# A change to a kernel

A Trainium2 kernel in raw Bass. Each change is traced through the code before it is run; then its result is given, and at the end why.

## The inputs

The reference program's inputs, by name, type and shape:

~~~text
x: float32 [16, 128, 128]
ctx_1024: float32 [16, 128, 128]
mask_BxS2_bf1: bool [16, 128]
L0_xattn_W_Q: float32 [128, 128]
L0_xattn_W_K: float32 [128, 128]
L0_xattn_W_V: float32 [128, 128]
L0_xattn_W_O: float32 [128, 128]
L0_ffn_rhs: float32 [128, 128]
L1_xattn_Wq: float32 [128, 128]
L1_xattn_bq: float32 [128]
L1_xattn_Wk: float32 [128, 128]
L1_xattn_bk: float32 [128]
L1_xattn_Wv: float32 [128, 128]
L1_xattn_bv: float32 [128]
L1_xattn_Wo: float32 [128, 128]
L1_xattn_bo: float32 [128]
L1_ffn_router_w: float32 [128, 8]
L1_ffn_w_gate: float32 [8, 128, 64]
L1_ffn_w_up: float32 [8, 128, 64]
L1_ffn_w_down: float32 [8, 64, 128]
L1_ffn_ws_gate: float32 [128, 128]
L1_ffn_ws_up: float32 [128, 128]
L1_ffn_ws_down: float32 [128, 128]
~~~

## The kernel

This version passes the check below. Parts that the changes do not touch are left out, as marked.

~~~python
from contextlib import ExitStack
import numpy as np
import concourse.bass as bass
from concourse import mybir
F32 = mybir.dt.float32
F32R = mybir.dt.float32r
BF16 = mybir.dt.bfloat16
U8 = mybir.dt.uint8
ALU = mybir.AluOpType
ACT = mybir.ActivationFunctionType
AX = mybir.AxisListType
B, S, D = 16, 128, 128
GB = 4
# ... lines 14 to 17 left out
NE, FE, FS = 8, 64, 128
NC = NE * FE // 128
# ... lines 20 to 25 left out
PACK = [("ident", 128), ("wq0", 128), ("wk0", 128), ("wv01", 256), ("mask0", 4), ("mask1", 4),
        ("bq1", 1), ("bk1", 1), ("bv1", 1), ("wo0", 128), ("rhsT", 128), ("wq1", 128), ("wk1", 128), ("wo1", 128),
        ("bo1", 128), ("maskM", 4), ("tri", 64), ("rowM", GB * 4),
# ... lines 29 to 38 left out
BANK_USES = {
# ... lines 40 to 47 left out
BANK_OF = {use: bank for bank, uses in BANK_USES.items() for use in uses}
def upto(g, use):
    uses = BANK_USES[BANK_OF[use]]
# ... lines 51 to 56 left out
def build(nc, x_d, ctx_d, mask_d, pack_d, out_d):
    with ExitStack() as stack:
# ... lines 59 to 63 left out
        def const(name):
            return pack[:, COL[name][0]:COL[name][1]]
        ident, mask0, mask1, maskM = const("ident"), const("mask0"), const("mask1"), const("maskM")
        down = const("down").rearrange("p (c d) -> p c d", c=NB)
# ... lines 68 to 70 left out
        routerH, routerL = sb("routerH", [128, NE], F32R), sb("routerL", [128, NE], F32R)
# ... lines 72 to 130 left out
        tke, tkp, rank, Wt = (sb(n, [128, GB, NE]) for n in ("tke", "tkp", "rank", "Wt"))
        ge, gt, gmix = (sb(n, [128, GB, NE, NE]) for n in ("ge", "gt", "gmix"))
# ... lines 133 to 136 left out
        bank = {"A0": psA[:, 0:512], "A1": psA[:, 512:1024]}
        for n in ("C0", "C1", "C2", "C3", "D", "O"):
            bank[n] = stack.enter_context(nc.psum_tensor("ps" + n, [128, 512], F32))[:, :]
# ... lines 140 to 149 left out
        ln = [{n: sem(f"ln{i}_{n}") for n in ("stats", "mv", "var", "rstd", "shift", "out")} for i in range(4)]
# ... lines 151 to 161 left out
        tks = {n: sem("tk_" + n) for n in ("max", "exp", "sum", "rec", "p", "gt", "ge", "mix", "max2", "rank", "w")}
# ... lines 163 to 176 left out
        def has_next(g):
            return not (isinstance(g, int) and g == NG - 1)
        @block.sync
        def _(sp):
# ... lines 181 to 208 left out
            def queries_in(g, b):
                if b == 0:
                    sp.wait_ge(q_written, 48 * g + 48)
                if b >= 2:
                    use = f"s{4 * b - 5}"
                    sp.wait_ge(full[BANK_OF[use]], upto(g, use))
# ... lines 215 to 224 left out
            for i, end in enumerate(SPLITS):
                sp.dma_start(pack[:, at:end], pack_d[:, at:end]).then_inc(s_pack[i], 16)
                at = end
# ... lines 228 to 230 left out
            def stage_a(g):
                keys_out(g)
                if has_next(g):
                    load_ctx(g + 1)
                keys_in(g)
                if has_next(g):
# ... lines 237 to 247 left out
                queries_in(m, 3)
                store(m)
            skewed(sp, stage_a, both, stage_c)
            sp.wait_ge(s_out, 16 * NG + 1)
        @block.gpsimd
        def _(pool):
            p = nc.gpsimd
            p.memset(nhalf[:], -0.5).then_inc(zeroed, 1)
            def zeros():
                p.memset(ones[:], 1.0).then_inc(cst["ones"], 1)
                for t in (Kg0, Vm0, VS1, negM1, MX, lgs, Wx, Qg1, QS1):
                    a = t[:]
                    p.memset(a.bitcast(F32) if a.dtype == F32R else a, 0.0).then_inc(zeroed, 1)
                p.memset(y3[:], 0.0).then_inc(s_out, 1)
            def rstd(i, g):
                pool.wait_ge(ln[i]["var"], g + 1)
                p.tensor_tensor(lnrs[i][:], lnve[i][:], nhalf[:], ALU.pow).then_inc(ln[i]["rstd"], 1)
            def masks(g):
                pool.wait_ge(mk["row"], g + 1)
                wait(pool, mk["fill"], g * GB)
                p.tensor_tensor(omk[:], ones[:].unsqueeze(1).to_broadcast([128, GB, 128]), mrow[:], ALU.subtract)
                p.tensor_tensor(mdiag[:], mrow[:], ident.unsqueeze(1).to_broadcast([128, GB, 128]),
                                ALU.mult).then_inc(mk["diag"], 1)
            def headsum(g, b):
                n = GB * g + b
                pool.wait_ge(exp0, n + 1)
                e = E0[b % 2]
                if b >= 2 or not first_group(g):
                    pool.wait_ge(hrec_ready, n - 1)
                p.tensor_tensor(hs[:, 0:4], e[:, 0:4], e[:, 4:8], ALU.add).then_inc(hs_step, 1)
                pool.wait_ge(hs_step, 2 * n + 1)
                p.tensor_tensor(hs[:, 4:6], hs[:, 0:2], hs[:, 2:4], ALU.add).then_inc(hs_step, 1)
                pool.wait_ge(hs_step, 2 * n + 2)
                p.tensor_tensor(hsum[b % 2][:], hs[:, 4], hs[:, 5], ALU.add).then_inc(hsum_ready, 1)
            def bias_residual(g):
                pool.wait_ge(x2_ready, g + 1)
                pool.wait_ge(cst["cb"], 1)
# ... lines 285 to 294 stand in the diff
                zeros()
                pool.wait_ge(s_pack[0], 16)
                pool.wait_ge(s_pack[1], 16)
                pool.wait_ge(s_pack[2], 16)
                pool.wait_ge(zeroed, 10)
                pool.wait_ge(cst["ones"], 1)
                masks(g)
                for b in range(GB):
                    headsum(g, b)
                rstd(1, g)
                rstd(2, g)
                bias_residual(g)
                rstd(0, g + 1)
            def both(g):
                masks(g)
                for b in range(GB):
# ... lines 311 to 324 stand in the diff
            a = nc.scalar
            def wfull(use, g):
                act.wait_ge(full[BANK_OF[use]], upto(g, use))
            def normalize(i, src, g):
                act.wait_ge(ln[i]["shift"], g + 1)
                if i == 0:
                    wait(act, full["A1"], prev(g, "lnT2"))
                elif i == 1:
                    wait(act, q_int, g)
                elif i == 2:
                    act.wait_ge(full["A0"], upto(g, "lnT0"))
                for b in range(GB):
                    ins = a.activation(lnx[i][:, b], src[:, b], ACT.Identity, bias=lnnm[i][:, b:b + 1],
                                       scale=lnrs[i][:, b:b + 1])
                ins.then_inc(ln[i]["out"], 1)
            def prev(g, use):
                return 0 if first_group(g) else upto(g - 1, use)
            def a1_ln(g):
                act.wait_ge(s_x, 16 * g + 16)
                normalize(0, xin, g)
            def a1_t(g):
                wfull("lnT0", g)
                a.copy(lnT0[:], bank["A0"]).then_inc(drained["A0"], 1)
                wfull("ctxT", g)
                a.copy(ctxT[:], bank["A1"]).then_inc(drained["A1"], 1)
            def a1_q(g):
                wfull("Q0", g)
                wait(act, biased0, GB * g)
                for j in range(4):
                    ins = a.activation(Qm0[:, j], bank["A0"], ACT.Copy, scale=mask0[:, j:j + 1])
                ins.then_inc(drained["A0"], 1)
            def a1_v(g):
                wfull("V0", g)
                wait(act, av0, GB * g)
                dst = bass.AP(tensor=Vm0[:].tensor, offset=0, ap=[[GB * H0 * 32, 128], [64, GB * 4], [48, 2], [1, DH0]])
                a.copy(dst, bank["A0"].rearrange("p (n j d) -> p n j d", j=2, d=DH0)).then_inc(drained["A0"], 1)
            def a2_exp(g, b):
                n = GB * g + b
                act.wait_ge(biased0, n + 1)
                if b >= 2 or not first_group(g):
                    act.wait_ge(av0, n - 1)
                a.activation(E0[b % 2][:].rearrange("p h q -> p (h q)"), psA[:, :], ACT.Exp, scale=0.25).then_inc(exp0, 1)
# ... lines 367 to 374 left out
            def a3_k1(g):
                wfull("K1", g)
                wait(act, k_written, 48 * g)
                a.activation(Kh1[:], bank["A1"], ACT.Identity, bias=const("bk1")).then_inc(kh1_ready, 1)
# ... lines 379 to 394 left out
            def a3_q1(g):
# ... lines 396 to 398 left out
                a.activation(Qh1[:], bank["A0"], ACT.Identity, bias=const("bq1")).then_inc(qh1_ready, 1)
            def c1_exp(m, u):
                use = f"s{u}"
                wfull(use, m)
                if u == 8:
                    act.wait_ge(av_even, 2 * m + 1)
                elif u == 12:
                    act.wait_ge(full["C3"], upto(m, "AV01"))
                a.activation(E1[u // 4 % 2][:, u % 4].rearrange("p j q -> p (j q)"), bank[BANK_OF[use]], ACT.Exp,
                             scale=SCALE1).then_inc(drained[BANK_OF[use]], 1)
            def c1_out(m, half):
                use = ("AV01", "AV23")[half]
                wfull(use, m)
                a.copy(OU[:, 2 * half:2 * half + 2].rearrange("p b w q -> p (b w q)"),
                       bank[BANK_OF[use]]).then_inc(drained[BANK_OF[use]], 1)
# ... lines 414 to 421 left out
            def c2_router(m):
                wfull("lg", m)
                a.copy(lgs[0:NE, :], bank["C1"][0:NE, :]).then_inc(drained["C1"], 1)
            def c2_exp(m):
                act.wait_ge(drained["C2"], upto(m, "lgT"))
                a.activation(tke[:], tke[:], ACT.Exp).then_inc(tks["exp"], 1)
            def c2_w(m):
                wfull("WtT", m)
                a.copy(Wx[0:NE, :], bank["D"][0:NE, :]).then_inc(wxh_ready, 1)
            def c2_silu(m, i):
                wfull(f"G{i}", m)
                if i >= 2:
                    last = "U0" if i == 2 else f"W{i - 3}"
                    act.wait_ge(drained[BANK_OF[last]], upto(m, last))
                a.activation(sg[i % 2][:], bank[BANK_OF[f"G{i}"]], ACT.Silu).then_inc(drained[BANK_OF[f"G{i}"]], 1)
            act.wait_ge(s_pack[0], 16)
            a.copy(identr[:], ident).then_inc(cst["act"], 1)
            def late_constants():
                act.wait_ge(s_pack[1], 16)
                act.wait_ge(s_pack[2], 16)
                act.wait_ge(s_pack[3], 16)
                a.copy(routerH[:], const("router"))
                a.copy(guH[:].rearrange("p k c f -> p (k c f)"), raw_gu)
                a.copy(rowM[:], const("rowM"))
                a.copy(selW[:].rearrange("p c k -> p (c k)"), raw_sel).then_inc(cst["whi"], 1)
            def stage_a(g):
                a1_ln(g)
                a1_t(g)
                a1_q(g)
                act.wait_ge(zeroed, 10)
                a1_v(g)
                for b in range(GB):
                    a2_exp(g, b)
                    if b == 0:
                        late_constants()
                a3_ctx(g)
                a3_o0(g)
                a3_k1(g)
                a3_km(g)
                a3_v1(g)
                normalize(1, x1, g)
                normalize(2, x2, g)
                a3_t2(g)
                a3_q1(g)
                a1_ln(g + 1)
            def both(g):
                m = g - 1
# ... lines 469 to 482 stand in the diff
                c2_oT(m)
                a3_k1(g)
                a3_km(g)
                a3_v1(g)
                c2_ln(m)
                normalize(1, x1, g)
                c2_t(m)
                c2_router(m)
                c2_exp(m)
                c2_silu(m, 0)
                c2_silu(m, 1)
                c2_w(m)
                normalize(2, x2, g)
                c2_silu(m, 2)
# ... lines 497 to 505 stand in the diff
                    if u == 11:
                        c1_out(m, 0)
                c1_out(m, 1)
                c2_oT(m)
                c2_ln(m)
                c2_t(m)
                c2_router(m)
                c2_exp(m)
                c2_silu(m, 0)
                c2_silu(m, 1)
                c2_w(m)
                for i in range(2, NB):
                    c2_silu(m, i)
            skewed(act, stage_a, both, stage_c)
        @block.vector
        def _(dve):
            v = nc.vector
            def wfull(use, g):
                dve.wait_ge(full[BANK_OF[use]], upto(g, use))
            def stats(i, src, g):
                for b in range(GB):
                    ins = v.bn_stats(lnst[i][:, b], src[:, b])
                ins.then_inc(ln[i]["stats"], 1)
                dve.wait_ge(ln[i]["stats"], g + 1)
                v.memset(pause[:], 0.0)
                for b in range(GB):
                    ins = v.bn_aggr(lnmv[i][:, b], lnst[i][:, b])
                ins.then_inc(ln[i]["mv"], 1)
                dve.wait_ge(ln[i]["mv"], g + 1)
                v.tensor_scalar(lnve[i][:], lnmv[i][:, :, 1], EPS, None, ALU.add).then_inc(ln[i]["var"], 1)
            def shift(i, g):
                dve.wait_ge(ln[i]["rstd"], g + 1)
                v.scalar_tensor_tensor(out=lnnm[i][:], in0=lnmv[i][:, :, 0], scalar=-1.0, in1=lnrs[i][:],
                                       op0=ALU.mult, op1=ALU.mult).then_inc(ln[i]["shift"], 1)
            def a1_mask(g):
                dve.wait_ge(s_mk, 16 * g + 16)
                wait(dve, mk["diag"], g)
# ... lines 543 to 548 left out
            def a2_max(g, b):
                dve.wait_ge(scored0, GB * g + b + 1)
                v.tensor_reduce(negM0[:], psA[:, :].rearrange("p (h q) -> p q h", h=H0), AX.X, ALU.max,
                                negate=True).then_inc(m0_ready, 1)
            def a2_norm(g, b):
                n = GB * g + b
                dve.wait_ge(hsum_ready, n + 1)
                if b >= 2 or not first_group(g):
                    dve.wait_ge(attn0, n - 1)
                v.reciprocal(hrec[b % 2][:], hsum[b % 2][:]).then_inc(hrec_ready, 1)
                dve.wait_ge(hrec_ready, n + 1)
                e = E0[b % 2]
                v.tensor_tensor(e[:], e[:], hrec[b % 2][:].unsqueeze(1).to_broadcast([128, H0, S]), ALU.mult).then_inc(attn0, 1)
            def a3_fill(g):
# ... lines 563 to 569 left out
                for b in range(GB):
                    v.scalar_tensor_tensor(out=fill[:, b], in0=omk[:, b], scalar=mfill4[:, b:b + 1], in1=mdiag[:, b],
                                           op0=ALU.mult, op1=ALU.add).then_inc(mk["fill"], 1)
            def a3_sums(g):
                if not first_group(g):
                    dve.wait_ge(full["D"], upto(g - 1, "AV23"))
                dst = bass.AP(tensor=VS1[:].tensor, offset=32, ap=[[GB * H1 * 64, 128], [H1 * 64, GB], [256, 4], [65, 4]])
                src = mkeep4[:].unsqueeze(2).unsqueeze(3).to_broadcast([128, GB, 4, 4])
                v.tensor_copy(dst, src).then_inc(ones1_ready, 1)
            def a3_k1(g):
                dve.wait_ge(kh1_ready, g + 1)
                wait(dve, k_written, 48 * g)
                v.scalar_tensor_tensor(out=Kl1[:], in0=bank["A1"], scalar=const("bk1"), in1=Kh1[:].bitcast(F32),
                                       op0=ALU.add, op1=ALU.subtract).then_inc(drained["A1"], 1)
            def a3_x1(g):
                wfull("O0p", g)
                v.tensor_tensor(x1[:], bank3("A0"), xin[:], ALU.add).then_inc(drained["A0"], 1)
# ... lines 587 to 589 left out
            def a3_quant(g):
# ... lines 591 to 593 left out
                v.tensor_scalar(lscale[:], amax[:], 1e-12, INV127, ALU.max, ALU.mult).then_inc(q_scale, 1)
                dve.wait_ge(q_scale, g + 1)
                v.reciprocal(lrec[:], lscale[:]).then_inc(q_rec, 1)
                dve.wait_ge(q_rec, g + 1)
                for b in range(GB):
                    ins = v.tensor_scalar(qz[:, b], lnx[1][:, b], lrec[:, b:b + 1], MAGIC, ALU.mult, ALU.add)
                ins.then_inc(q_int, 1)
            def a3_qT(g):
                wfull("qT", g)
                v.tensor_scalar(qT[:], bank["A1"], -MAGIC, None, ALU.add).then_inc(drained["A1"], 1)
            def a3_x2(g):
                wfull("qmm", g)
                for b in range(GB):
                    ins = v.scalar_tensor_tensor(out=qres[:, b], in0=bank3("A0")[:, b], scalar=lscale[:, b:b + 1],
                                                 in1=rscale[:], op0=ALU.mult, op1=ALU.mult)
                ins.then_inc(drained["A0"], 1)
                dve.wait_ge(drained["A0"], upto(g, "qmm"))
                wait(dve, xb_ready, g)
                v.tensor_tensor(x2[:], x1[:], qres[:], ALU.add).then_inc(x2_ready, 1)
                dve.wait_ge(x2_ready, g + 1)
                stats(2, x2, g)
            def a3_q1(g):
                dve.wait_ge(qh1_ready, g + 1)
                wait(dve, q_written, 48 * g)
                v.scalar_tensor_tensor(out=Ql1[:], in0=bank["A0"], scalar=const("bq1"), in1=Qh1[:].bitcast(F32),
                                       op0=ALU.add, op1=ALU.subtract).then_inc(drained["A0"], 1)
            def b_max(m, u):
                use = f"max{u}"
                wfull(use, m)
                v.tensor_reduce(negM1[:, 4 * u:4 * u + 4], bank[BANK_OF[use]].rearrange("p (j k) -> p j k", j=4), AX.X,
                                ALU.max, negate=True).then_inc(drained[BANK_OF[use]], 1)
            def b_mx(m):
                wfull("MT", m)
                src = bank["D"][0:64, 0:128].unsqueeze(1).to_broadcast([64, 4, 128])
                v.tensor_tensor(MX[0:64], src, maskM[0:64].unsqueeze(2).to_broadcast([64, 4, 128]),
                                ALU.mult).then_inc(drained["D"], 1)
            def c2_rec(m):
                for half in range(2):
                    use = f"TO{half}"
# ... lines 633 to 641 stand in the diff
                                    Rq[:, half].unsqueeze(3).to_broadcast([128, 8, 4, DH1]),
                                    ALU.mult).then_inc(drained[BANK_OF[use]], 1)
            def c2_x3(m):
                wfull("O1p", m)
                dve.wait_ge(xb_ready, m + 1)
                v.tensor_tensor(x3[:], bank3("C3"), xb[:], ALU.add).then_inc(drained["C3"], 1)
                dve.wait_ge(drained["C3"], upto(m, "O1p"))
                stats(3, x3, m)
            def c2_t(m):
                dve.wait_ge(t3h_ready, m + 1)
                v.tensor_tensor(T3l[:], bank["C0"], T3h[:].bitcast(F32), ALU.subtract).then_inc(drained["C0"], 1)
            def c2_soft(m):
                wfull("lgT", m)
                lg = bank3("C2")[:, :, 0:NE]
                v.tensor_reduce(tk["nmax"][:], lg, AX.X, ALU.max, negate=True).then_inc(tks["max"], 1)
                dve.wait_ge(tks["max"], m + 1)
                v.tensor_tensor(tke[:], lg, tk["nmax"][:].unsqueeze(2).to_broadcast([128, GB, NE]), ALU.add)\
                    .then_inc(drained["C2"], 1)
            def c2_topk(m):
                dve.wait_ge(tks["exp"], m + 1)
                v.tensor_reduce(tk["sum"][:], tke[:], AX.X, ALU.add).then_inc(tks["sum"], 1)
                dve.wait_ge(tks["sum"], m + 1)
                v.reciprocal(tk["rec"][:], tk["sum"][:]).then_inc(tks["rec"], 1)
                dve.wait_ge(tks["rec"], m + 1)
                v.tensor_tensor(tkp[:], tke[:], tk["rec"][:].unsqueeze(2).to_broadcast([128, GB, NE]), ALU.mult)\
                    .then_inc(tks["p"], 1)
                dve.wait_ge(tks["p"], m + 1)
                pj = tkp[:].unsqueeze(2).to_broadcast([128, GB, NE, NE])
                pi = tkp[:].unsqueeze(3).to_broadcast([128, GB, NE, NE])
# ... lines 671 to 676 stand in the diff
                v.tensor_reduce(rank[:], gt[:], AX.X, ALU.add).then_inc(tks["rank"], 1)
                dve.wait_ge(tks["rank"], m + 1)
                v.scalar_tensor_tensor(out=Wt[:], in0=rank[:], scalar=TOPK - 0.5, in1=tkp[:], op0=ALU.is_lt,
                                       op1=ALU.mult).then_inc(tks["w"], 1)
            def c2_w(m):
                dve.wait_ge(wxh_ready, m + 1)
                v.tensor_tensor(Wx[32:32 + NE, :], bank["D"][0:NE, :], Wx[0:NE, :].bitcast(F32),
                                ALU.subtract).then_inc(drained["D"], 1)
            def c2_hidden(m, i):
                n = NB * m + i
                bG, bU = BANK_OF[f"G{i}"], BANK_OF[f"U{i}"]
                dve.wait_ge(drained[bG], upto(m, f"G{i}"))
                wfull(f"U{i}", m)
                if i == 0:
                    v.tensor_tensor(hid[0][:], sg[0][:], bank[bU], ALU.mult).then_inc(drained[bU], 1)
                    return
                v.tensor_tensor(sg[i % 2][:], sg[i % 2][:], bank[bU], ALU.mult).then_inc(drained[bU], 1)
                wfull(f"W{i - 1}", m)
                dve.wait_ge(drained[bU], upto(m, f"U{i}"))
                if i >= 2:
                    dve.wait_ge(down_done, n - 1)
                v.tensor_tensor(hid[i % 2][:], sg[i % 2][:], bank["D"], ALU.mult).then_inc(drained["D"], 1)
            def c2_out(m):
                dve.wait_ge(down_done, NB * m + NB)
                dve.wait_ge(s_out, 16 * m + 1)
                v.tensor_tensor(y3[:], bank3("O"), x3[:], ALU.add).then_inc(y_drained, 1)
            def setup():
                dve.wait_ge(s_mask, 16)
                v.tensor_copy(mf[:], m8[:]).then_inc(cst["mf"], 1)
                dve.wait_ge(cst["psT"], 1)
                v.tensor_copy(mcol[:], bank["C0"][:, 0:B]).then_inc(cst["mcol"], 1)
                dve.wait_ge(cst["psN"], 1)
                dve.wait_ge(cst["mcol"], 1)
                v.tensor_scalar(mtmp[:, 0], bank["C1"][:, 0:B], 1.0, None, ALU.max).then_inc(cst["mtmp"], 1)
                v.tensor_scalar(mtmp[:, 2], bank["C1"][:, 0:B], 0.5, None, ALU.is_lt).then_inc(cst["mtmp"], 1)
                dve.wait_ge(cst["mtmp"], 2)
                v.reciprocal(mtmp[:, 1], mtmp[:, 0]).then_inc(cst["mtmp"], 1)
                v.tensor_tensor(mkeep[:], mcol[:], mtmp[:, 2], ALU.add).then_inc(cst["masks"], 1)
                dve.wait_ge(cst["mtmp"], 3)
                v.tensor_tensor(mfill[:], mcol[:], mtmp[:, 1], ALU.mult).then_inc(cst["masks"], 1)
                dve.wait_ge(cst["masks"], 2)
            def setup2():
                dve.wait_ge(s_pack[1], 16)
                v.tensor_reduce(rtmp[:, 0:1], const("rhsT"), AX.X, ALU.max, apply_absolute_value=True).then_inc(cst["rq"], 1)
                dve.wait_ge(cst["rq"], 1)
                v.tensor_scalar(rtmp[:, 1:2], rtmp[:, 0:1], 1e-12, INV127, ALU.max, ALU.mult).then_inc(cst["rq"], 1)
# ... lines 723 to 725 left out
                v.tensor_scalar(rq[:, 0], const("rhsT"), rtmp[:, 2:3], MAGIC, ALU.mult, ALU.add).then_inc(cst["rq"], 1)
                v.tensor_copy(rq[:, 1], rtmp[:, 1:2].to_broadcast([128, 128])).then_inc(cst["rq"], 1)
                v.tensor_copy(y3[:, 0], const("bv1").to_broadcast([128, 128])).then_inc(cst["rq"], 1)
# ... lines 729 to 731 left out
                v.tensor_tensor(cb1[:], bank["C2"][:, 256:384], const("bo1"), ALU.add).then_inc(cst["cb"], 1)
            def setup3():
                dve.wait_ge(s_pack[2], 16)
                dve.wait_ge(cst["whi"], 1)
                v.tensor_tensor(routerL[:], const("router"), routerH[:].bitcast(F32), ALU.subtract)
                dve.wait_ge(s_pack[3], 16)
                v.tensor_tensor(guL[:].rearrange("p k c f -> p (k c f)"), raw_gu,
                                guH[:].rearrange("p k c f -> p (k c f)").bitcast(F32), ALU.subtract).then_inc(cst["wlo"], 1)
            def a1_stats(g):
                dve.wait_ge(s_x, 16 * g + 16)
                stats(0, xin, g)
            def stage_a(g):
                a1_stats(g)
                dve.wait_ge(s_pack[0], 16)
                setup()
                shift(0, g)
                a1_mask(g)
                dve.wait_ge(zeroed, 10)
                a1_k(g)
                a3_fill(g)
                a3_sums(g)
                a2_max(g, 0)
                setup2()
                for b in range(1, GB):
                    a2_max(g, b)
                    a2_norm(g, b - 1)
                a2_norm(g, GB - 1)
                a3_k1(g)
                a3_x1(g)
                a3_stats1(g)
                setup3()
                shift(1, g)
                a3_quant(g)
                a3_qT(g)
                a3_x2(g)
                shift(2, g)
                a3_q1(g)
                a1_stats(g + 1)
                shift(0, g + 1)
# ... lines 771 to 817 stand in the diff
                for u in range(16):
                    b_max(m, u)
                b_mx(m)
                c2_rec(m)
                c2_x3(m)
                shift(3, m)
                c2_t(m)
                c2_soft(m)
                c2_topk(m)
                c2_keep(m)
                c2_hidden(m, 0)
                c2_w(m)
                for i in range(1, NB):
                    c2_hidden(m, i)
                c2_out(m)
            skewed(dve, stage_a, both, stage_c)
        @block.tensor
        def _(pe):
            t = nc.tensor
            def claim(use, g):
                bk = BANK_OF[use]
                if bk in ("A0", "A1") or BANK_USES[bk].index(use) > 0:
                    wait(pe, drained[bk], upto(g, use) - 1)
                return bank[bk]
            def done(ins, use):
                ins.then_inc(full[BANK_OF[use]], 1)
            def wdrained(use, g):
                pe.wait_ge(drained[BANK_OF[use]], upto(g, use))
            def turn(use, src, g):
                ps = claim(use, g)
                for b in range(GB):
                    ins = t.transpose(ps[:, 128 * b:128 * b + 128], src[:, b], ident)
                done(ins, use)
            def project(use, w, xT, g):
                ps = claim(use, g)
                done(t.matmul(ps, w, xT, start=True, stop=True), use)
            def a1(g):
# ... lines 855 to 858 left out
            def a1_p(g):
                wdrained("lnT0", g)
                project("Q0", const("wq0"), lnT0[:], g)
                wdrained("ctxT", g)
                project("K0", const("wk0"), ctxT[:], g)
            def a1_v(g):
                ps = claim("V0", g)
                for b in range(GB):
                    ins = t.matmul(ps[:, 128 * b:128 * b + 128], ctxT[:, 128 * b:128 * b + 128], const("wv01")[:, 0:128],
                                   start=True, stop=True)
                done(ins, "V0")
            def a2_scores(g, b):
                n = GB * g + b
                if b == 0:
                    pe.wait_ge(drained["A0"], upto(g, "V0"))
                    pe.wait_ge(drained["A1"], upto(g, "K0"))
                else:
                    pe.wait_ge(exp0, n)
                cols = slice(128 * b, 128 * b + 128)
                for k in range(2):
                    ins = t.matmul(psA[:, 512 * k:512 * k + 512], Kg0[:, k, cols], Qm0[:, :, cols], start=True, stop=True)
                ins.then_inc(scored0, 1)
            def a2_bias(g, b):
                n = GB * g + b
                pe.wait_ge(m0_ready, n + 1)
                mv = negM0[:].unsqueeze(1).to_broadcast([128, 4, S])
                for k in range(2):
                    ins = t.matmul(psA[:, 512 * k:512 * k + 512], identr[:], mv, start=False, stop=True,
                                   skip_group_check=True)
                ins.then_inc(biased0, 1)
            def a2_av(g, b):
                n = GB * g + b
                pe.wait_ge(attn0, n + 1)
                if b == 0:
                    wait(pe, o0_drained, g)
                cols = slice(128 * b, 128 * b + 128)
                for j in range(2):
                    for p in range(4):
                        ins = t.matmul(bank["O"][32 * p:32 * p + 32, cols], Vm0[:, b, 2 * p + j, :], E0[b % 2][:, 2 * p + j, :],
                                       start=(j == 0), stop=(j == 1), tile_position=(0, 32 * p))
                ins.then_inc(av0, 1)
# ... lines 900 to 906 left out
            def a3_k1(g):
                wdrained("cfT", g)
                project("K1", const("wk1"), cfT[:], g)
            def a3_v1(g):
                ps = claim("V1", g)
                for b in range(GB):
                    ins = t.matmul(ps[:, 128 * b:128 * b + 128], ctxT[:, 128 * b:128 * b + 128],
                                   const("wv01")[:, 128:256], start=True, stop=True)
                done(ins, "V1")
            def a3_o0(g):
                pe.wait_ge(o0_drained, g + 1)
                ps = claim("O0p", g)
                for b in range(GB):
                    ins = t.matmul(ps[:, 128 * b:128 * b + 128], O0T[:, 128 * b:128 * b + 128], const("wo0"),
# ... lines 921 to 934 left out
            def a3_q1(g):
                wdrained("lnT2", g)
                project("Q1", const("wq1"), lnT2[:], g)
            def b_scores(m, u):
                b, G = divmod(u, 4)
                cols = slice(128 * b, 128 * b + 128)
                if u == 0:
                    pe.wait_ge(qg1_dma, 64 * m + 64)
                    pe.wait_ge(km1_ready, 4 * m + 4)
                ps = claim(f"max{u}", m)
                done(t.matmul(ps, Qg1[:, G, cols], Km1[:, :, cols], start=True, stop=True), f"max{u}")
# ... lines 946 to 950 left out
            def c1_scores(m, u):
                b, G = divmod(u, 4)
                cols = slice(128 * b, 128 * b + 128)
                if u == 0:
                    pe.wait_ge(ks1_dma, 16 * m + 16)
                    wdrained("MT", m)
                if G == 0:
                    pe.wait_ge(qs1_dma[b % 2], 128 * m + 64 * (b // 2) + 64)
                ps = claim(f"s{u}", m)
                t.matmul(ps, KS1[:, G, cols], QS1[:, b % 2, G].rearrange("r j q -> r (j q)"), start=True, stop=False)
                done(t.matmul(ps, rowM[:, u:u + 1].to_broadcast([128, 128]), MX[:].rearrange("p j q -> p (j q)"), start=False, stop=True), f"s{u}")
            def c1_av(m, b):
                for u in range(4 * b + 1, 4 * b + 4):
                    wdrained(f"s{u}", m)
                use = ("AV01", "AV23")[b // 2]
                if b == 0:
                    pe.wait_ge(ones1_ready, m + 1)
                    wdrained("V1", m)
                if b % 2 == 0:
                    claim(use, m)
                for w in range(2):
                    cols = slice(256 * (b % 2) + 128 * w, 256 * (b % 2) + 128 * w + 128)
                    for j in range(4):
                        for k in range(2):
                            G = 2 * w + k
                            ins = t.matmul(bank[BANK_OF[use]][64 * k:64 * k + 64, cols], VS1[:, b, 4 * G + j, :],
                                           E1[b % 2][:, G, j, :], start=(j == 0), stop=(j == 3), tile_position=(0, 64 * k))
                if b % 2:
                    done(ins, use)
                else:
                    ins.then_inc(av_even, 1)
            def c2_back(m, half):
                wdrained(("AV01", "AV23")[half], m)
                use = f"TO{half}"
                ps = claim(use, m)
                for n in range(4):
                    ins = t.transpose(ps[:, 128 * n:128 * n + 128], OU[:, 2 * half + n // 2, n % 2], ident)
# ... lines 988 to 992 left out
            def c2_o(m):
                wdrained("OT", m)
                ps = claim("O1p", m)
                for b in range(GB):
                    ins = t.matmul(ps[:, 128 * b:128 * b + 128], O1T[:, 128 * b:128 * b + 128], const("wo1"),
# ... lines 998 to 1006 left out
            def c2_router(m):
                wdrained("T3", m)
                ps = claim("lg", m)
                done(split_product(ps[0:NE, :], routerH[:], routerL[:]), "lg")
# ... lines 1011 to 1016 left out
            def c2_wT(m):
                pe.wait_ge(tks["w"], m + 1)
                ps = claim("WtT", m)
                for b in range(GB):
                    ins = t.transpose(ps[0:NE, 128 * b:128 * b + 128], Wt[:, b], ident)
# ... lines 1022 to 1028 left out
            def c2_w(m, i):
                if i == 1:
                    wdrained("WtT", m)
                ps = claim(f"W{i - 1}", m)
                done(t.matmul(ps, selW[:, i - 1], Wx[:], start=True, stop=True), f"W{i - 1}")
# ... lines 1034 to 1048 left out
                pe.wait_ge(cst["mcol"], 1)
                pe.wait_ge(cst["ones"], 1)
                t.matmul(bank["C1"][:, 0:B], ones[:], mcol[:], start=True, stop=True).then_inc(cst["psN"], 1)
            def setup2():
                pe.wait_ge(cst["rq"], 6)
                t.transpose(bank["C2"][:, 0:128], rq[:, 0], ident)
                t.transpose(bank["C2"][:, 128:256], rq[:, 1], ident)
                t.matmul(bank["C2"][:, 256:384], y3[:, 0], const("wo1"), start=True, stop=True).then_inc(cst["psR"], 1)
            def stage_a(g):
                setup()
                a1(g)
                a1_p(g)
                a1_v(g)
                pe.wait_ge(cst["act"], 1)
                for b in range(GB):
                    a2_scores(g, b)
                    if b == 1:
                        setup2()
                    if b > 1:
                        a2_av(g, b - 2)
                    a2_bias(g, b)
                a2_av(g, GB - 2)
                a3_ctx(g)
                a2_av(g, GB - 1)
                pe.wait_ge(s_pack[1], 16)
                a3_k1(g)
                a3_o0(g)
                a3_v1(g)
                a3_qT(g)
                a3_qmm(g)
                a3_t2(g)
                a3_q1(g)
                pe.wait_ge(cst["wlo"], 1)
            def c2_blocks(m, i):
                c2_w(m, i)
                if i + 1 < NB:
                    c2_gate(m, i + 1)
                    c2_up(m, i + 1)
# ... lines 1087 to 1117 stand in the diff
                c2_back(m, 1)
                a2_av(g, GB - 1)
                a3_k1(g)
                c2_oT(m)
                a3_o0(g)
                c2_o(m)
                a3_v1(g)
                c2_t(m)
                c2_router(m)
                c2_gate(m, 0)
                c2_lgT(m)
                a3_qT(g)
                c2_gate(m, 1)
                c2_up(m, 0)
                a3_qmm(g)
                c2_up(m, 1)
                c2_wT(m)
                c2_down(m, 0)
                c2_blocks(m, 1)
                a3_t2(g)
                c2_blocks(m, 2)
                a3_q1(g)
                c2_blocks(m, 3)
                c2_blocks(m, 4)
            def stage_c(m):
                for u in range(16):
                    b_scores(m, u)
                b_turn(m)
                for b in range(GB):
                    for u in range(4):
                        c1_scores(m, 4 * b + u)
                    if b > 0:
                        c1_av(m, b - 1)
                c2_back(m, 0)
                c1_av(m, GB - 1)
                c2_back(m, 1)
                c2_oT(m)
                c2_o(m)
# ... lines 1156 to 1168 left out
def kernel(x, ctx_1024, mask_BxS2_bf1, L0_xattn_W_Q, L0_xattn_W_K, L0_xattn_W_V, L0_xattn_W_O, L0_ffn_rhs,
# ... lines 1170 to 1175 left out
    def experts_in(w, ws):
        return np.concatenate([arr(w).transpose(1, 0, 2).reshape(D, NE * FE), arr(ws)], axis=1)
# ... lines 1178 to 1181 left out
    e8 = np.arange(NE)
    f = np.float32
    parts = {
# ... lines 1185 to 1193 left out
        "tri": np.broadcast_to((e8[None, :] < e8[:, None]).astype(f).reshape(1, NE * NE), (128, NE * NE)),
# ... lines 1195 to 1213 left out
~~~

## The check

Each version is built for the chip and then run in the instruction-level simulator with its race detector on. The run must end, and the outputs must be finite and agree with the reference within bounds. A version can fail by a data race, a semaphore race, a deadlock, NaN or inf, wrong values, a read of memory that it has not written, or a refusal by the build. The simulator fills memory that was never written with NaN and refuses most reads of bytes that still belong to an earlier tile.

## Change 1, to the kernel above

~~~diff
--- before.py
+++ after.py
@@ -285,10 +285,6 @@
                 if not first_group(g):
                     pool.wait_ge(drained["C3"], upto(g - 1, "O1p"))
                 p.tensor_tensor(xb[:], x2[:], cb1[:].unsqueeze(1).to_broadcast([128, GB, D]), ALU.add).then_inc(xb_ready, 1)
-            def mix(m):
-                pool.wait_ge(tks["ge"], m + 1)
-                tri = const("tri").rearrange("p (i j) -> p i j", i=NE).unsqueeze(1).to_broadcast([128, GB, NE, NE])
-                p.tensor_tensor(gmix[:], ge[:], tri, ALU.mult).then_inc(tks["mix"], 1)
             def stage_a(g):
                 pool.wait_ge(zeroed, 1)
                 rstd(0, g)
@@ -311,14 +307,12 @@
                     headsum(g, b)
                 rstd(3, g - 1)
                 rstd(1, g)
-                mix(g - 1)
+                if has_next(g):
+                    rstd(0, g + 1)
                 rstd(2, g)
                 bias_residual(g)
-                if has_next(g):
-                    rstd(0, g + 1)
             def stage_c(m):
                 rstd(3, m)
-                mix(m)
             skewed(pool, stage_a, both, stage_c)
         @block.scalar
         def _(act):
@@ -469,14 +463,18 @@
                 a1_t(g)
                 a1_q(g)
                 a1_v(g)
-                for b in range(GB):
-                    c1_exp(m, 4 * b)
-                    c1_exp(m, 4 * b + 1)
-                    a2_exp(g, b)
-                    c1_exp(m, 4 * b + 2)
-                    c1_exp(m, 4 * b + 3)
-                    if b == 2:
-                        c1_out(m, 0)
+                def exps(begin, end):
+                    for u in range(begin, end):
+                        c1_exp(m, u)
+                a2_exp(g, 0)
+                a2_exp(g, 1)
+                exps(0, 5)
+                a2_exp(g, 2)
+                exps(5, 10)
+                a2_exp(g, 3)
+                exps(10, 13)
+                c1_out(m, 0)
+                exps(13, 16)
                 c1_out(m, 1)
                 a3_ctx(g)
                 a3_o0(g)
@@ -497,9 +495,9 @@
                 a3_t2(g)
                 c2_silu(m, 3)
                 a3_q1(g)
-                c2_silu(m, 4)
                 if has_next(g):
                     a1_ln(g + 1)
+                c2_silu(m, 4)
             def stage_c(m):
                 for u in range(16):
                     c1_exp(m, u)
@@ -633,9 +631,6 @@
                     wfull(use, m)
                     ps = bank[BANK_OF[use]].rearrange("p (n c) -> p n c", n=8)
                     v.reciprocal(Rq[:, half], ps[:, :, 32:36]).then_inc(rec1, 1)
-                for half in range(2):
-                    use = f"TO{half}"
-                    ps = bank[BANK_OF[use]].rearrange("p (n c) -> p n c", n=8)
                     dve.wait_ge(rec1, 2 * m + half + 1)
                     out = Oq[:, 2 * half:2 * half + 2].rearrange("p b (n j d) -> p (b n) j d", j=4, d=DH1)
                     v.tensor_tensor(out, ps[:, :, 0:32].rearrange("p n (j d) -> p n j d", j=4),
@@ -671,6 +666,9 @@
                 v.tensor_tensor(gt[:], pj, pi, ALU.is_gt)
                 v.tensor_tensor(ge[:], pj, pi, ALU.is_ge).then_inc(tks["ge"], 1)
             def c2_keep(m):
+                dve.wait_ge(tks["ge"], m + 1)
+                tri = const("tri").rearrange("p (i j) -> p i j", i=NE).unsqueeze(1).to_broadcast([128, GB, NE, NE])
+                v.tensor_tensor(gmix[:], ge[:], tri, ALU.mult).then_inc(tks["mix"], 1)
                 dve.wait_ge(tks["mix"], m + 1)
                 v.tensor_tensor(gt[:], gt[:], gmix[:], ALU.max).then_inc(tks["max2"], 1)
                 dve.wait_ge(tks["max2"], m + 1)
@@ -771,47 +769,49 @@
             def both(g):
                 m = g - 1
                 a1_mask(g)
-                for u in range(4):
-                    b_max(m, u)
+                def maxima(begin, end):
+                    for u in range(begin, end):
+                        b_max(m, u)
+                maxima(0, 4)
                 a1_k(g)
-                for u in range(4, 12):
-                    b_max(m, u)
+                maxima(4, 10)
                 a2_max(g, 0)
-                for u in range(12, 16):
-                    b_max(m, u)
+                maxima(10, 16)
+                a2_max(g, 1)
                 b_mx(m)
+                a2_norm(g, 0)
+                a2_max(g, 2)
                 a3_fill(g)
-                a2_norm(g, 0)
-                for b in range(1, GB):
-                    a2_max(g, b)
-                    if b > 1:
-                        a2_norm(g, b - 1)
+                a2_norm(g, 1)
+                a2_max(g, 3)
+                a2_norm(g, 2)
                 a2_norm(g, GB - 1)
                 c2_rec(m)
+                c2_x3(m)
+                a3_x1(g)
                 a3_k1(g)
-                a3_x1(g)
-                c2_x3(m)
+                shift(3, m)
                 a3_stats1(g)
-                shift(3, m)
+                a3_sums(g)
                 shift(1, g)
-                a3_sums(g)
                 c2_t(m)
+                if has_next(g):
+                    a1_stats(g + 1)
                 a3_quant(g)
                 c2_soft(m)
                 a3_qT(g)
                 c2_topk(m)
+                c2_keep(m)
                 a3_x2(g)
-                c2_keep(m)
                 c2_hidden(m, 0)
+                c2_w(m)
                 shift(2, g)
-                c2_w(m)
+                if has_next(g):
+                    shift(0, g + 1)
                 c2_hidden(m, 1)
                 c2_hidden(m, 2)
                 c2_hidden(m, 3)
                 a3_q1(g)
-                if has_next(g):
-                    a1_stats(g + 1)
-                    shift(0, g + 1)
                 c2_hidden(m, 4)
                 c2_out(m)
             def stage_c(m):
@@ -1087,31 +1087,42 @@
                 c2_down(m, i)
             def both(g):
                 m = g - 1
+                def maxima(begin, end):
+                    for u in range(begin, end):
+                        b_scores(m, u)
+                def scores(begin, end):
+                    for u in range(begin, end):
+                        c1_scores(m, u)
                 a1(g)
-                for u in range(4):
-                    b_scores(m, u)
+                maxima(0, 4)
                 a1_p(g)
-                for u in range(4, 8):
-                    b_scores(m, u)
+                maxima(4, 8)
                 a1_v(g)
-                for u in range(8, 12):
-                    b_scores(m, u)
+                maxima(8, 10)
                 a2_scores(g, 0)
-                for u in range(12, 16):
-                    b_scores(m, u)
+                maxima(10, 14)
+                a2_bias(g, 0)
+                maxima(14, 16)
+                a2_scores(g, 1)
                 b_turn(m)
-                for b in range(GB):
-                    if b > 0:
-                        a2_scores(g, b)
-                    c1_scores(m, 4 * b)
-                    c1_scores(m, 4 * b + 1)
-                    a2_bias(g, b)
-                    c1_scores(m, 4 * b + 2)
-                    if b > 0:
-                        a2_av(g, b - 1)
-                    c1_scores(m, 4 * b + 3)
-                    if b > 0:
-                        c1_av(m, b - 1)
+                a2_bias(g, 1)
+                scores(0, 2)
+                a2_scores(g, 2)
+                scores(2, 4)
+                a2_av(g, 0)
+                scores(4, 5)
+                a2_bias(g, 2)
+                scores(5, 8)
+                c1_av(m, 0)
+                a2_scores(g, 3)
+                a2_av(g, 1)
+                scores(8, 10)
+                a2_bias(g, 3)
+                scores(10, 12)
+                c1_av(m, 1)
+                a2_av(g, 2)
+                scores(12, 16)
+                c1_av(m, 2)
                 c2_back(m, 0)
                 c1_av(m, GB - 1)
                 a3_ctx(g)
~~~

### Trace

1. The hunks, in diff order.
 - Pool: `mix` is deleted with its calls. `rstd(0, g + 1)` moves before `rstd(2, g)`.
 - ACT `both`: the order of `a2_exp`, `c1_exp` and `c1_out(m, 0)` changes (E0, E1, psA, C banks). `a1_ln(g + 1)` moves before `c2_silu(m, 4)`.
 - DVE `c2_rec`: two half loops become one (Rq, Oq, TO banks, `rec1`).
 - DVE `c2_keep`: gains the `gmix` multiply (`ge`, `tri`, `tks["mix"]`).
 - DVE `both`: maxima, norms, x3/x1/K1, `a3_sums`, `a1_stats(g + 1)`, `shift(0, g + 1)`, `c2_keep` and `c2_w` are reordered.
 - PE `both`: maxima, layer-0 scores, bias and AV are interleaved anew with `c1_scores` and `c1_av`.

2. Moved `mix`. Does DVE own every input? `ge` is written by DVE with `.then_inc(tks["ge"], 1)`. The new code waits `tks["ge"], m + 1`, writes `gmix`, increments `mix`, and waits `tks["mix"], m + 1` before reading it. The DRAIN gives no read-after-write safety on this engine, as the Trainium skill's VectorE page warns, so both waits matter and both are there. `gt` is issued before `ge` on the strict FIFO, and `gmix` is a further instruction between. `tri` comes from `pack`. The removed Pool code had waited for packs 0 to 2. DVE waits for packs 0, 1, 2 and 3 through `stage_a`, `setup2` and `setup3`. All operands are fp32 in SBUF over 128 partitions. `mix` still rises once per group, and its only printed waiter is DVE.

3. `c2_rec`. For half 0: `wfull`, the reciprocal raises `rec1` to 2m+1, the wait is 2m+1, then the multiply. Half 1 takes it to 2m+2. The old form could have had 2m+2 before the first multiply, but the threshold is only 2m+1. Can the new order block? Half 1 needs `c2_back(m, 1)` on PE, which waits for AV23 drained by ACT `c1_out(m, 1)`. Neither needs anything later on DVE. If TO1 shared TO0's bank, half 0 would now be drained first. This closes.

4. First part of `both`, g=1, m=0. Layer-0 counts start at 4.
 - PE issues max0..9, then `a2_scores(1,0)`: `scored0`=5. DVE does max0..9, then `a2_max(1,0)` waits 5. It depends on no later PE item.
 - PE max10..13 then `a2_bias(1,0)` waits `m0_ready`≥5, set by DVE before max10. `biased0`=5 lets ACT set `exp0`=5. PE max14..15, then `a2_scores(1,1)` waits `exp0`≥5.
 - Is `negM0` overwritten early? `a2_max(1,1)` waits `scored0`≥6, whose matmul waited for `exp0`≥5, which waited for `biased0`≥5. The bias matmul had read it. Ordered.
 - `b_turn` follows DVE's max15; DVE needs `scored0`=6, already issued, before `b_mx`. `a2_bias(1,1)` waits 6, supplied by `a2_max(1,1)` before `b_mx`. No cycle.

5. Middle part. Can ACT's long exp runs block PE?
 - PE: s0, s1, `a2_scores(1,2)` waits `exp0`≥6. ACT gives 6 before its first `c1_exp`.
 - PE s2, s3, `a2_av(1,0)` waits `attn0`≥5. DVE `a2_norm(1,0)` needs Pool `headsum`, which needs `exp0`≥5. Present.
 - s4 is issued, then `a2_bias(1,2)`. ACT runs exps 0..4 then `a2_exp(1,2)`, waiting `biased0`≥7 and `av0`≥5. DVE's `a2_max(1,2)` stands after `a2_norm(1,0)`. Satisfied.
 - PE s5..7, `c1_av(0,0)` waits for s1..s3. `a2_scores(1,3)` waits `exp0`≥7, which ACT provides before exp 5.
 - `a2_av(1,1)` waits `attn0`≥6. PE s8, s9 then `a2_bias(1,3)`. ACT exp 8 waits `av_even`≥1, raised by `c1_av(0,0)`; exp 9 is followed by `a2_exp(1,3)` with `biased0`≥8 and `av0`≥6. Both are supplied.

6. E0 and E1 reuse. E0[0] at b=2 is guarded by `av0`≥5, and E0[1] at b=3 by `av0`≥6. E1[0] at u=8 is guarded by `av_even`; E1[1] at u=12 by full C3 at AV01, raised in `c1_av(0,1)`. PE issues `c1_av(m, 1)` before s12, and it waits only on s5..s7, drained earlier. No reuse is uncovered.

7. Exp 12 before `c1_out(m, 0)`. Could s12 sit in C3 after AV01? Then PE's claim would wait for the drain by `c1_out`, behind exp 12: a cycle. The `BANK_USES` table is left out, so s12's bank is not visible. The printed code shows AV01 in C3 and AV23 in D; it does not print an s12 use in C3. The suspicion stays as a residue, not a finding. With s12 elsewhere, `c1_out(m, 0)` waits only for AV01, and `c2_back(m, 0)` comes after both.

8. psA after the last exp. Can `a3_ctx(g)` write while `a2_exp(g, 3)` reads, a PSUM collision by the skill's PSUM page? PE first runs `c1_av(m, 3)`, which waits for s13..s15 drained. ACT issues those exps after `a2_exp(g, 3)`, and ACT is strict FIFO. Ordered.

9. DVE tail. `c2_x3(m)` now precedes `a3_x1` and `a3_k1`. It needs `O1p`, from PE `c2_o`. Before it PE has `a3_k1`, `c2_oT`, `a3_o0`; these need cfT, Oq and O0 drained, not K1 or O0p drained by DVE. PE's `a3_v1`, which may need them, comes after `c2_o`. `xb_ready`≥m+1 is from the previous group. No cycle.

10. Layer-norm order. DVE produces variances 3, 1, 0 (g+1), 2; Pool now runs 3, 1, 0, 2. They match. `shift(1, g)` precedes DVE `c2_t(m)`, and ACT's `normalize(1)` precedes its `c2_t`. `a3_sums` keeps its wait on AV23. In the last group `has_next` is false on Pool, DVE and ACT alike.

11. `a1_stats(g + 1)` before `a3_quant`. It waits `s_x` ≥ 16g+32. Is that load held behind something DVE does later, such as `a3_q1`, or does it overwrite `xin` early? DVE has passed `a3_x1(g)`, the last printed DVE reader of `xin`. The SP lines for `both` and the x load are left out, so its place against the query DMAs cannot be checked. The store cannot precede it: even the old code had `a1_stats(g + 1)` before `c2_out(m)`. The LN statistic buffers' allocation is also left out. ACT's `wait(act, full["A1"], prev(g, "lnT2"))` guards lnx[0] against lnx[2] reads, and PE's `a3_t2` precedes it.

12. FFN tail. `c2_keep` before `a3_x2` needs only DVE results. `c2_w` before `shift(2)` needs `wxh_ready`: ACT `c2_w` precedes `normalize(2)`, and PE `c2_wT` needs only `tks["w"]` and earlier work. DVE `hidden(1)` needs W0, issued by PE before gate 2. `hidden(3)` needs W2, after PE `a3_q1`, which needs only ACT's lnT2 copy. ACT `a1_ln(g + 1)` before silu 4 needs `shift(0, g + 1)`, which DVE issues before `hidden(1)`. `hidden(4)` then gets silu 4. No cycle appears.

13. No printed line yields a fault. The riskiest new access is `a1_stats(g + 1)` reading `xin` early, held by `dve.wait_ge(s_x, 16 * g + 16)` at g+1. The remaining risk is deadlock through unseen SP order or the bank of s12. The forecast is that the version passes.

Verdict before the run: it passes the check (chance of passing: 80 in 100).

### Result

The version passed the check.

## Why change 1 passed

A near version deadlocked:

~~~text
DeadlockException: Deadlock detected!
simulate(): machine quiescent with 9 timeline(s) still parked — deadlock:
  Core 0: ACT waits for DVE, DVE waits for ACT.
  The program has branches, so an instruction said to be still to come may never run.
  Core 0: ACT is stuck at I-700 (EventSemaphore, just before kernel.py:331): ln1_shift (Sem153) is 1 and must be >= 2. DVE I-1368 (TensorScalarPtr, kernel.py:536) would add 1, but comes 1 instruction after I-1366, where DVE is stuck; 1 more instruction would add to it.
[cut]
~~~

From that version to this one:

~~~diff
--- before.py
+++ after.py
@@ -794,6 +794,6 @@
                 a3_stats1(g)
                 a3_sums(g)
+                shift(1, g)
                 c2_t(m)
-                shift(1, g)
                 if has_next(g):
                     a1_stats(g + 1)
~~~

The place most easily broken is the DVE tail, where the layer-norm steps of group g are interleaved with the FFN steps of group m. ACT issues `normalize(1, x1, g)` before `c2_t(m)`. `normalize` begins with `act.wait_ge(ln[i]["shift"], g + 1)`, and DVE supplies that count in `shift(1, g)`. DVE's `c2_t(m)` begins with `dve.wait_ge(t3h_ready, m + 1)`. The increment of `t3h_ready` stands in left-out lines, but it is likely ACT's `c2_t`, since the message says ACT and DVE wait for each other.

With `shift(1, g)` first, as here and in the kernel before the change, ACT passes `normalize(1, x1, g)` and reaches its own `c2_t(m)`, and DVE then gets `t3h_ready`. The near version has DVE issue `c2_t(m)` first. At g=1 DVE stops there, `ln1_shift` stays at 1 where ACT needs 2, and the missing add is DVE I-1368, one instruction after I-1366, where DVE is stuck. ACT therefore never reaches its `c2_t(m)`.

The deciding rule comes from the code and the message: each engine's waits block what follows them in its own stream, so two engines must meet paired waits in compatible order.

The other moves close too. `gmix` is written after the wait on `tks["ge"]` and read after the wait on `tks["mix"]`, and Pool's `rstd` order 3, 1, 0, 2 matches DVE's.

On a chip. No chip run of this version is shown, and a pass in the simulator leaves that open.

The trace in hindsight. The forecast was right. Step 10 decided it: it set `shift(1, g)` ahead of DVE `c2_t(m)` and ACT's `normalize(1)` ahead of its `c2_t`. It did not say that swapping the DVE pair deadlocks, and step 13 named `a1_stats(g + 1)` as the riskiest access instead.

Step 12 is false in "which needs only ACT's lnT2 copy": `project("Q1", ...)` also calls `claim`, which waits on `drained["A0"]` for the preceding use of that bank.

Step 7 (the bank of s12) and step 11 (SP order and the statistic buffers) rested on left-out lines. The pass settles that neither blocks or races in the simulator. The source of `t3h_ready` is unprinted too.

To carry over. When a change interleaves two groups' steps on several engines, compare for each pair of engines the order of the waits and of the increments that feed them. A step that feeds the other engine's earlier wait must stand before a step that waits for that engine's later work.
